# A change to a kernel

A Trainium2 kernel in Tile. Each change is traced through the code before it is run; then its result is given, and at the end why.

## The inputs

From the reference program:

~~~python
kernel_name = 'mk_adj_resnorm_d4_adj_64_d46c98'
~~~

The reference program's inputs, by name, type and shape:

~~~text
x: float32 [3327, 64]
adj: float32 [3327, 3327]
L0_gnn_W: float32 [64, 128]
L1_gnn_weight: float32 [64, 64]
L1_gnn_bias: float32 [64]
L2_gnn_W: float32 [128, 64]
L2_gnn_b: float32 [64]
L3_gnn_weight: float32 [64, 64]
L3_gnn_bias: float32 [64]
~~~

## The kernel

This version passes the check below. Parts that the changes do not touch are left out, as marked.

~~~python
from contextlib import ExitStack
import concourse.bass as bass
import concourse.tile as tile
from concourse import mybir
from concourse._compat import with_exitstack
from concourse.masks import make_identity
FP = mybir.dt.float32
BF = mybir.dt.bfloat16
I32 = mybir.dt.int32
U16 = mybir.dt.uint16
U8 = mybir.dt.uint8
AF = mybir.ActivationFunctionType
ALU = mybir.AluOpType
AX = mybir.AxisListType
PSUM = bass.MemoryType.PSUM
N = 3327
P = 128
NB = 26
NP = NB * P
D = 64
CH = 832
HC = CH // 2
NCH = NP // CH
ORDER = (0, 3, 1, 2)
GROUPS = {0: (0, 6), 3: (20, 26), 1: (6, 13), 2: (13, 20)}
ORDER2 = (2, 3, 1, 0)
GROUPS2 = {2: (13, 19), 3: (19, 26), 1: (7, 13), 0: (0, 7)}
GB = 7
PAIRS = [0, 1, 2, 3, 4, 5, 10, 11, 12, 6, 7, 8, 9]
EARLY = 9
LN_EPS = 1e-5
MIN_NORM = 1e-15
MAP_MIN = 1e-15
TANH_CLIP = 1.0 - 1e-5
N0 = 0.25
C1, C2, C3 = 0.666678, 0.39892487, 0.31451103
LN_SHIFT = 40
RSQRT_MAGIC = 1597463007.0
S_FAR = 60.0
F3 = -0.40563387
FD = -1.39663527
FB = 0.04357218
FG = 1.76325574
NEAR_SS = S_FAR * LN_EPS / (1.0 - S_FAR / D) if S_FAR < D else 1e30
MAX_NEIGH = 100
LATE_RANKS = 3
LATE_LAG = 2
# ... lines 48 to 56 left out
LATE_AT = 3
L3_ENGINES = "VSVVS"
BITS_AHEAD = 9
L3_FIRST = "VVSVSS"
L3_MADE = (6, 6, 7, 8, 9, 11, 13)
L3_LATER = 12
AHEAD3 = (4, 5)
L3_AMONG = {2: (1, 3, 5, 7, 9, 11, 12), 3: range(13)}
L3_LEFT = 16
L3_BESIDE = 12
LAST_PAIR = 3
# ... lines 68 to 82 left out
):
    nc = tc.nc
    const = ctx.enter_context(tc.tile_pool(name="const", bufs=1))
    nodes = ctx.enter_context(tc.tile_pool(name="nodes", bufs=1))
    small = ctx.enter_context(tc.tile_pool(name="small", bufs=2))
    adjp = ctx.enter_context(tc.tile_pool(name="adjp", bufs=4))
    yp = ctx.enter_context(tc.tile_pool(name="yp", bufs=2))
    w0 = const.tile([D, 2, D], FP, name="w0")
    nc.scalar.dma_start(out=w0, in_=w0t.rearrange("(t k) f -> k t f", t=2))
    ident = const.tile([P, P], FP, name="ident")
    make_identity(nc, ident)
    basis = const.tile([D, D], FP, name="basis")
# ... lines 95 to 101 left out
    def issue_after(ins, other):
        tc.add_manual_dep(
            ins.ins, other.ins.name,
            mybir.DependencyInfo(mybir.DependencyClass.NoSync, mybir.DependencyReason.DATA),
            reason="order",
        )
    def turn(t, dst, behind=None):
        m = const.tile([P, 2], FP, name="turn_m", bufs=2)[0 : t.shape[0], :]
        issued = nc.vector.tensor_reduce(m[:, 0:1], t, axis=AX.X, op=ALU.add)
        if behind is not None:
            issue_after(issued, behind)
        nc.vector.scalar_tensor_tensor(
            m[:, 1:2], m[:, 0:1], -0.125, t[:, 0:1], op0=ALU.mult, op1=ALU.add
        )
        nc.vector.tensor_scalar(m[:, 1:2], m[:, 1:2], 1.0 / 7, None, op0=ALU.mult)
        nc.vector.tensor_scalar(dst[:, 1:D], t[:, 1:D], m[:, 1:2], None, op0=ALU.add)
        return nc.vector.tensor_scalar(dst[:, 0:1], m[:, 0:1], 0.125, None, op0=ALU.mult)
    nc.vector.tensor_add(w0[:, 0, :], w0[:, 0, :], ident[0:D, 0:D])
    w0r = const.tile([D, 2, D], FP, name="w0r")
    for k in range(2):
        turned = turn(w0[:, k, :], w0r[:, k, :])
    w1s = const.tile([D, D], FP, name="w1s")
    w2s = const.tile([D, 2, D], FP, name="w2s")
    w3s = const.tile([D, D], FP, name="w3s")
    b2s = const.tile([1, D], FP, name="b2s")
    bias = {name: const.tile([P, 1, D], FP, name=f"bias_{name}") for name in ("b1", "b3")}
    def load_weights():
        nc.sync.dma_start(out=w1s, in_=w1)
        nc.sync.dma_start(out=w2s, in_=w2.rearrange("(t k) f -> k t f", t=2))
        nc.sync.dma_start(out=w3s, in_=w3)
        nc.sync.dma_start(out=b2s, in_=b2.partition_broadcast(1))
        nc.sync.dma_start(out=bias["b1"][:, 0, :], in_=b1.partition_broadcast(P))
        nc.sync.dma_start(out=bias["b3"][:, 0, :], in_=b3.partition_broadcast(P))
    sign = const.tile([P, 1], FP, name="sign")
# ... lines 136 to 138 left out
    exp_bias = const.tile([P, 1], FP, name="exp_bias")
    nc.gpsimd.memset(exp_bias, 0.5 * LN_SHIFT * 0.6931471805599453)
    ln_eps = const.tile([P, 1], FP, name="ln_eps")
    nc.gpsimd.memset(ln_eps, LN_EPS)
    far_bias = const.tile([P, 1], FP, name="far_bias")
    nc.gpsimd.memset(far_bias, FB - 0.5)
    tri = const.tile([P, P], BF, name="tri")
# ... lines 146 to 155 left out
    minus = const.tile([P, P], BF, name="minus")
    nc.gpsimd.memset(minus, -1.0)
    minus_last = const.tile([P, 1], FP, name="minus_last")
    last_bias = const.tile([P, 1], FP, name="last_bias")
# ... lines 160 to 165 left out
    nothing = const.tile([P, 1], FP, name="nothing")
    deg = const.tile([P, NB], FP, name="deg")
    ones = const.tile([P, 1], FP, name="ones")
    nc.gpsimd.memset(ones, 1.0)
    real = const.tile([P, NB], FP, name="real")
# ... lines 171 to 175 left out
    near = const.tile([P, NB], FP, name="near_nodes")
    n_near = const.tile([1, 1], I32, name="n_near")
    om = const.tile([P, NB], FP, name="om")
    scale1 = const.tile([P, NB], FP, name="scale1")
    scale2 = const.tile([P, NB], FP, name="scale2")
    w1r = const.tile([D, D], FP, name="w1r")
    wl1 = const.tile([P, D + 2], FP, name="wl1")
    wl2 = const.tile([P, 2 * D], FP, name="wl2")
    nc.gpsimd.memset(wl1, 0.0)
    nc.gpsimd.memset(wl2, 0.0)
    rank = nodes.tile([P, NCH - 1, NB, CH], U8, name="rank")
    xr = nodes.tile([P, NB, D], FP, name="xr")
    nc.gpsimd.memset(xr[:, :, 0:1], 0.0)
    sums = nodes.tile([P, NP], FP, name="sums")
    xu = nodes.tile([P, NB, D + 2], FP, name="xu")
    uw = nodes.tile([P, 2, NP], FP, name="uw")
    ut, wt = uw[:, 0, :], uw[:, 1, :]
    twice = nodes.tile([P, GB, 2, D], FP, name="twice")
    last_a = nodes.tile([P, CH], FP, name="last_a")
    last_more = nodes.tile([P, CH], U8, name="last_more")
    y_last = nodes.tile([P, GB, D], FP, name="y_last")
    ss_last = nodes.tile([P, GB], FP, name="ss_last")
# ... lines 198 to 200 left out
    def load_adj(c, jp, t=None):
        if isinstance(t, list):
            for k in range(2):
                nc.sync.dma_start(out=t[k], in_=adjt[c, 2 * jp + k])
            return t
        if t is None:
            t = adjp.tile([P, 2, CH], FP, name="adj", tag="adj")
        nc.sync.dma_start(out=t, in_=adjt[c, 2 * jp : 2 * jp + 2].rearrange("b p i -> p b i"))
        return t
    class Banks:
        def __init__(self, stack, name):
            self.pool = stack.enter_context(tc.tile_pool(name=name, bufs=1, space=PSUM))
            self.turns = [0, 1, 2]
        def pair(self, which=None):
            if which is None:
                which = self.turns.pop(0)
                self.turns.append(which)
            return self.pool.tile([P, 2, 512], FP, name=f"two{which}", tag=f"two{which}")
        def short(self):
            which = self.turns.pop(0)
            self.turns.insert(1, which)
            return self.pair(which)
        def one(self, which):
            return self.pool.tile([P, 512], FP, name=f"one{which}", tag=f"one{which}")
    def per_block(t, nb, width):
        if len(t.shape) == 3:
            t = t.rearrange("p t c -> p (t c)")
        return t[:, 0 : nb * width].rearrange("p (b f) -> p b f", f=width)
    def col(t, nb, width=D):
        return t[:, 0:nb].unsqueeze(2).to_broadcast([P, nb, width])
    def blocks_of(c, groups=GROUPS):
        return (*groups[c], groups[c][1] - groups[c][0])
    class Work:
        def __init__(self, nb, bank=None):
            self.nb, self.bank, self.tiles = nb, bank, {}
        def __call__(self, name):
            in_psum = ("root", "ss", "s", "a")
            if self.bank is None or name not in in_psum:
                if name not in self.tiles:
                    self.tiles[name] = small.tile([P, GB], FP, name=name, tag=name)
                return self.tiles[name][:, 0 : self.nb]
            k = GB * (D + in_psum.index(name))
            return self.bank[:, k : k + self.nb]
    def root_steps(v, work, result="root"):
        y, h = work("root"), work("part")
        r = y if result == "root" else work(result)
# ... lines 247 to 249 left out
        for step in range(3):
# ... lines 251 to 256 left out
            )
    def rsqrt(v, work, result="root"):
        y, h = work("root"), work("part")
        nc.vector.tensor_scalar(
            y.bitcast(I32), v.bitcast(I32), -0.5, RSQRT_MAGIC, op0=ALU.mult, op1=ALU.add
        )
        nc.vector.tensor_mul(h, v, y)
        nc.vector.tensor_mul(h, h, y)
        nc.vector.scalar_tensor_tensor(h, h, -10.0 / 3, h, op0=ALU.add, op1=ALU.mult)
        nc.vector.scalar_tensor_tensor(y, h, 5.0, y, op0=ALU.add, op1=ALU.mult)
        nc.vector.scalar_tensor_tensor(h, v, -27.0 / 1024, y, op0=ALU.mult, op1=ALU.mult)
        nc.vector.tensor_mul(h, h, y)
        r = y if result == "root" else work(result)
        nc.vector.scalar_tensor_tensor(r, h, 9.0 / 16, y, op0=ALU.add, op1=ALU.mult)
        return r
    def all_of(steps):
        while True:
            try:
                next(steps)
            except StopIteration as end:
                return end.value
    def step(steps, behind):
        issued = next(steps, None)
        if issued is None:
            return False
        if behind is not None:
            for ins in issued if isinstance(issued, list) else [issued]:
                issue_after(ins, behind)
        return True
    def sum_of_squares(y, nb, s, alone=False, sq=None, made=None):
        width = y.shape[2]
        if sq is None:
            sq = small.tile([P, GB, D], FP, name="sq", tag="sq", bufs=1)
        if alone:
            nc.vector.tensor_mul(sq[:, 0:nb, 0:width], y, y)
        else:
            squares = nc.scalar.activation(sq[:, 0:nb, 0:width], y, AF.Square)
            if made is not None:
                made.append(squares)
        return nc.vector.tensor_reduce(s, sq[:, 0:nb, 0:width], axis=AX.X, op=ALU.add)
    def variance(s, work):
        v = work("var")
        return v, nc.vector.tensor_scalar(v, s, 1.0 / D, LN_EPS, op0=ALU.mult, op1=ALU.add)
    def deviation(s, work):
        return rsqrt(variance(s, work)[0], work)
    def table_root(s, work, behind=None):
        y, h = work("root"), work("part")
        issued = nc.scalar.activation(y, s, AF.Abs_reciprocal_sqrt, bias=ln_eps, scale=1.0 / D)
        if behind is not None:
            issue_after(issued, behind)
        nc.vector.scalar_tensor_tensor(h, s, D * LN_EPS, y, op0=ALU.add, op1=ALU.mult)
        nc.vector.tensor_mul(h, h, y)
        nc.vector.scalar_tensor_tensor(y, h, -3.0 * D, y, op0=ALU.add, op1=ALU.mult)
        return y
    def table_norm(s, work):
        y, h = work("root"), work("part")
        nc.scalar.activation(y, s, AF.Abs_reciprocal_sqrt)
        nc.vector.tensor_mul(h, s, y)
        nc.vector.tensor_mul(h, h, y)
        nc.vector.scalar_tensor_tensor(h, h, -10.0 / 3, h, op0=ALU.add, op1=ALU.mult)
        nc.vector.scalar_tensor_tensor(y, h, 5.0, y, op0=ALU.add, op1=ALU.mult)
        return y
    def node_tile(name):
        return yp.tile([P, GB, D], FP, name=name, tag="y")
    def keep_sums(c, acc, row, both=False):
        for h in range(2):
            issued = (nc.vector.tensor_copy if both and h == 0 else nc.scalar.copy)(
                sums[row : row + D, bass.ds(c * CH + h * HC, HC)], acc[h * D : (h + 1) * D, 0:HC]
            )
            if h == 0:
                first = issued
        return first
    def halves(t):
        return t.rearrange("p (h c) -> p h c", h=2)
    def aggregate_pair(acc, x, a2, jp, first, last, behind=None):
        for k in (1, 0):
            a = a2[k] if isinstance(a2, list) else a2[:, k, :]
            for h in range(2):
                issued = nc.tensor.matmul(
                    acc[h * D : (h + 1) * D, 0:HC], lhsT=x[:, 2 * jp + k, 0:D],
                    rhs=a[:, bass.ts(h, HC)],
                    start=(first and k == 1), stop=(last and k == 0),
                )
                if behind is not None:
                    issue_after(issued, behind)
        return issued
    class Ranks:
        def __init__(self, rank, mp, masked):
            self.rank, self.mp, self.masked, self.after = rank, mp, masked, None
        def mask(self, jp, a2):
            mask = self.mp.tile([P, 2, CH], U16, name="mask", tag="m16").bitcast(BF)
            if isinstance(a2, list):
                for k, a in enumerate(a2):
                    issued = nc.vector.tensor_scalar(
                        mask[:, k, :], a, 0.0, None, op0=ALU.not_equal
                    )
            else:
                issued = nc.vector.tensor_scalar(mask, a2, 0.0, None, op0=ALU.not_equal)
            self.masked.append([self, jp, mask, False])
            carry(self.masked)
            return issued
    class Places:
        def __init__(self, banks):
            self.banks, self.turn = banks, 0
        def zero(self):
            t = self.free()
            self.turn = 2 - self.turn
            return t
        def one(self):
            return self.banks.pair(1)
        def free(self):
            return self.banks.pair(self.turn)
    def carry(masked):
        if not masked or masked[0][3]:
            return
        ranks, _, mask, _ = masked[0]
        masked[0][3] = True
        if ranks.after is not None:
            last = mask[P - 32 : P, 1, :]
            ranks.carried = nc.vector.scalar_tensor_tensor(
                halves(last), ranks.after[P - 32 : P, :, 0:HC], minus_last[P - 32 : P, :],
                halves(last), op0=ALU.mult, op1=ALU.add,
            )
    def count(masked, places, left=0, behind=None):
        issued = None
        while len(masked) > left:
# ... lines 383 to 415 left out
    def sums0(c, bank):
        b0, b1_, nb = blocks_of(c)
        last = c == ORDER[-1]
# ... lines 419 to 424 left out
        rd = small.tile([P, GB], FP, name="rd", tag="rd")
# ... lines 426 to 430 left out
        ss = ss_last[:, 0:nb] if last else Work(nb)("ss")
# ... lines 432 to 435 left out
        one, two = scale1[:, b0:b1_], scale2[:, b0:b1_]
# ... lines 437 to 440 left out
        return y, ss
    def features0(c, y, ss, work, aside=False):
        b0, b1_, nb = blocks_of(c)
        half, s, inverse, a = work("vn"), work("s"), work("var"), work("a")
# ... lines 445 to 473 left out
    def finish0(c, bank):
        y, ss = yield from sums0(c, bank)
        yield from features0(c, y, ss, Work(blocks_of(c)[2]), True)
    def transposes0(c, place, behind=None, aside=False, k0=0, k1=GB):
        b0, _, nb = blocks_of(c)
        k1 = min(k1, nb)
# ... lines 480 to 489 left out
    with ExitStack() as l0s:
        banks = Banks(l0s, "l0psum")
        l0 = l0s.enter_context(tc.tile_pool(name="l0", bufs=1))
        mp = l0s.enter_context(tc.tile_pool(name="l0m", bufs=L0_SPILL + 3))
        places = Places(banks)
        x0w = l0.tile([P, NB, D], FP, name="x0w")
# ... lines 496 to 509 left out
        def later_weights(behind):
            w1h = const.tile([D, D], FP, name="w1h")
            turn(w1s, w1h, behind)
            b1s = const.tile([P, D], FP, name="b1s")
# ... lines 514 to 533 left out
            for t in (w3s, bias["b3"][:, 0, :]):
                mean = const.tile([P, 1], FP, name="mean")[0 : t.shape[0], :]
# ... lines 536 to 538 left out
        def load_xt(cols):
            nc.sync.dma_start(out=ut[0:D, cols], in_=xt[:, cols])
# ... lines 541 to 545 left out
        masked, issued, counted, side = [], None, None, None
# ... lines 547 to 589 left out
        nearest = small.tile([P, 1], FP, name="nearest", tag="nearest")
# ... lines 591 to 594 left out
    def adj_pairs(there):
        for c in ORDER:
            for jp in PAIRS:
                yield c, jp, there.pop(0) if there else load_adj(c, jp)
    def finish1(c, y, work):
        in_steps = c != ORDER[-1]
        b0, b1_, nb = blocks_of(c)
        ss, v, vn = work("ss"), work("var"), work("vn")
# ... lines 603 to 614 left out
        v, _ = variance(ss, work)
# ... lines 616 to 619 left out
    def layer1_far(banks):
        with tc.tile_pool(name="l1w", bufs=1) as wp:
            def tile_p():
                return wp.tile([P, CH], FP, name="p", tag="p", bufs=4)
            def tile_s():
                return wp.tile([P, CH], FP, name="s", tag="s", bufs=L1_AHEAD + 3)
            def far_v(c, jb, after):
                v = banks.pair()
                for h in range(2):
                    rows = slice(h * D, (h + 1) * D)
                    issued = nc.tensor.matmul(
                        v[:, h, 0:HC], lhsT=wt[rows, bass.ts(jb, P)],
                        rhs=ut[rows, bass.ds(c * CH + h * HC, HC)], start=True, stop=True,
                    )
                    if after is not None:
                        issue_after(issued, after)
                return v[:, :, 0:HC], issued
            def far_factors(v, a, engine):
                p = tile_p()
                issued = nc.vector.scalar_tensor_tensor(
# ... lines 640 to 644 left out
                    def last():
                        return nc.vector.scalar_tensor_tensor(
                            halves(s), v, FG, halves(p), op0=ALU.add, op1=ALU.mult
                        )
# ... lines 649 to 653 left out
            def far_aggregate(jb, s, acc, first, last, after):
                for h in range(2):
                    issued = nc.tensor.matmul(
                        acc[h * D : (h + 1) * D, 0:HC], lhsT=xu[:, jb, 0:D],
                        rhs=s[:, bass.ts(h, HC)], start=first, stop=last,
                    )
                    if after is not None and h == 0:
                        issue_after(issued, after)
                return issued
            def keep1(c, acc):
                keep_sums(c, acc, D)
                last = c == ORDER[-1]
                for h in range(2) if last else range(1):
                    cols = bass.ds(c * CH + h * HC, HC) if last else bass.ts(c, CH)
                    (nc.vector if last else nc.gpsimd).tensor_mul(
                        sums[0:D, cols], sums[D : 2 * D, cols], ut[D : 2 * D, cols]
                    )
            def own1(c, bank, ks, after):
                b0, b1_, nb = blocks_of(c)
                for k in ks:
                    if k < nb:
                        issued = nc.tensor.matmul(
                            per_block(bank, nb, D)[:, k, :], lhsT=ut[0:D, bass.ts(b0 + k, P)],
                            rhs=w1r, start=True, stop=True,
                        )
                        issue_after(issued, after)
            def epilogue1(c, bank, which, after=None):
# ... lines 681 to 690 left out
                u = small.tile([P, GB], FP, name="u1", tag="u1")
# ... lines 692 to 694 left out
                z = wp.tile([P, GB, D], FP, name="z1", tag="z")[:, 0:nb, :]
# ... lines 696 to 710 left out
            pairs = adj_pairs(first_pairs)
            waiting, last, side, total, summed, kept = [], None, None, NCH * NB, None, {}
            for start in range(0, total + L1_AHEAD, L1_GROUP):
                group = range(start, start + L1_GROUP)
# ... lines 715 to 726 left out
                for i in group:
                    p_issued, next_last = None, None
                    if made:
# ... lines 730 to 732 left out
                        s, next_last, p_issued = far_factors(v, a, engine)
                        waiting.append((jb, s))
                    if last is not None:
                        issued = last()
# ... lines 737 to 761 left out
                for i in group:
# ... lines 763 to 765 left out
                    if j == 0:
                        acc = banks.one(n % 2)
                    summed = far_aggregate(*waiting.pop(0), acc, j == 0, j == NB - 1, v_issued)
                    if j == NB - 1:
                        keep1(ORDER[n], acc)
# ... lines 771 to 776 left out
    def layer1_near():
# ... lines 778 to 780 left out
        with tc.tile_pool(name="l1", bufs=1) as l1, tc.tile_pool(
            name="l1w", bufs=2
        ) as wp, tc.tile_pool(name="l1y", bufs=1) as yp, tc.tile_pool(
            name="l1pair", bufs=2, space=PSUM
        ) as pp, tc.tile_pool(name="l1acc", bufs=1, space=PSUM) as accp, tc.tile_pool(
            name="l1ep", bufs=2, space=PSUM
        ) as epp:
            xn = xu
            lden = l1.tile([D + 2, NP], FP, name="lden")
            rhs1, ld2 = ut[0 : D + 2, :], wt[0 : D + 2, :]
            for c in ORDER:
# ... lines 792 to 794 left out
                s = small.tile([P, GB], FP, name="s", tag="s")
# ... lines 796 to 800 left out
                xb = yp.tile([P, GB, D + 2], FP, name="xb", tag="m1")
# ... lines 802 to 804 left out
                for k0 in range(0, nb, 4):
                    kn = min(4, nb - k0)
                    cols = bass.ds((b0 + k0) * P, kn * P)
                    t1 = epp.tile([P, 512], FP, name="t1", tag="ep")
                    t2 = epp.tile([P, 512], FP, name="t2", tag="ep")
# ... lines 810 to 818 left out
            def pair_norms(c, jb, h):
                den = wp.tile([P, HC], FP, name="den", tag="den")
                d2 = wp.tile([P, HC], FP, name="d2", tag="d2")
                cols = bass.ds(c * CH + h * HC, HC)
                pd = pp.tile([P, 512], FP, name="pd", tag="pd")
                pn = pp.tile([P, 512], FP, name="pn", tag="pn")
# ... lines 825 to 832 left out
                p = wp.tile([P, HC], FP, name="p", tag="p")
                nc.gpsimd.tensor_mul(p, d2, den)
                q = wp.tile([P, HC], FP, name="q", tag="q")
                nc.scalar.activation(q, p, AF.Ln, scale=float(2.0**LN_SHIFT))
                return den, d2, p, q
            def pair_factors(den, d2, p, q):
                nc.scalar.activation(q, q, AF.Exp, bias=exp_bias, scale=-0.5)
                t = wp.tile([P, HC], FP, name="t", tag="t")
                nc.scalar.activation(t, q, AF.Square)
                nc.vector.tensor_mul(t, t, p)
                nc.vector.scalar_tensor_tensor(q, t, -3.0, q, op0=ALU.add, op1=ALU.mult)
                nc.vector.scalar_tensor_tensor(d2, d2, -0.5, q, op0=ALU.mult, op1=ALU.mult)
                nc.vector.tensor_scalar_min(den, d2, TANH_CLIP)
                return den, q, p, t
            def aggregate(jb, h, n, q, p, t, a, acc, first, last):
# ... lines 848 to 850 left out
                z = wp.tile([P, HC], FP, name="z", tag="z", bufs=1)
                nc.scalar.activation(z, n, AF.Square)
                s = wp.tile([P, HC], FP, name="s", tag="s")
# ... lines 854 to 857 left out
                near = wp.tile([P, HC], U8, name="near", tag="near")
# ... lines 859 to 865 left out
            def epilogue1(c):
# ... lines 867 to 870 left out
                pm = epp.tile([P, 512], FP, name="pm", tag="ep")
# ... lines 872 to 876 left out
                m = yp.tile([P, GB, D + 2], FP, name="m1", tag="m1")[:, 0:nb, :]
                nc.scalar.copy(m, pm)
                u = small.tile([P, GB], FP, name="u1", tag="u1")
                xm = small.tile([P, GB], FP, name="xm", tag="xm")
# ... lines 881 to 892 left out
                aggt = yp.tile([D, GB * P], FP, name="aggt", tag="xm")
                for k0 in range(0, nb, 4):
                    kn = min(4, nb - k0)
                    pt = epp.tile([P, 512], FP, name="pt", tag="ep")
# ... lines 897 to 899 left out
                pv = per_block(epp.tile([P, 512], FP, name="pv", tag="ep"), nb, D)
# ... lines 901 to 909 left out
            for c in ORDER:
                acc = accp.tile([P, 2, 512], FP, name="acc1", tag="acc")
# ... lines 912 to 931 left out
    def half_of(t, k):
        return t[:, bass.ts(k, 2 * CH)].rearrange("p (b i) -> p b i", b=2)
    def load_ahead2(more):
        def load(k, t):
            return load_adj(ORDER2[0], PAIRS[k], t)
        loaded = [load(k, half_of(*t)) for k, t in enumerate(((ut, 0), (wt, 0), (wt, 1)))]
        yield loaded
        places = [[more(2 * i + k) for k in range(2)] for i in range(4)]
        loaded += [load(3 + k, t) for k, t in enumerate((*places, half_of(ut, 1)))]
        yield
        loaded.append(load(8, half_of(ut, 0)))
    def begin2(banks, loading, loaded, behind):
        next(loading)
        acc = banks.pair(banks.turns[0])[:, 0, :]
        rows = last_rows([(c, rank[:, c]) for c in ORDER2 if c != LATE_RANKS])
        next(rows)
        for i in range(EARLY):
            aggregate_pair(acc, xr, loaded[i], PAIRS[i], i == 0, False, behind)
            if i == 0:
                all_of(loading)
        return acc, rows
    def layers_2_and_3(banks, acc, done, rows, there):
        with tc.tile_pool(name="l2m", bufs=10) as mp, tc.tile_pool(name="late", bufs=1) as late:
            parts = late.tile([P, NB, 3 * D], BF, name="parts")
            def prologue2(c, behind):
                b0, b1_, nb = blocks_of(c, GROUPS2)
                cols = bass.ds(b0 * P, nb * P)
                pt = banks.pair(2).rearrange("p t c -> p (t c)")
                for k in range(nb):
                    issued = nc.tensor.transpose(pt[0:D, bass.ts(k, P)], xr[:, b0 + k, :], ident)
                    issue_after(issued, behind)
                nc.scalar.copy(sums[0:D, cols], pt[0:D, 0 : nb * P])
                nc.gpsimd.memset(sums[0:1, cols], 1.0)
                x2 = twice[:, 0:nb, 0, :]
                m = small.tile([P, GB], FP, name="x2_m", tag="x2_m")
                xs = xr[:, b0:b1_, 1:D]
                issued = nc.vector.tensor_reduce(m[:, 0:nb], xs, axis=AX.X, op=ALU.add)
                if c == ORDER2[0]:
                    issue_after(issued, done)
                nc.vector.tensor_scalar(x2[:, :, 0], m[:, 0:nb], 0.125, None, op0=ALU.mult)
                nc.vector.tensor_scalar(m[:, 0:nb], m[:, 0:nb], -1.0 / 56, None, op0=ALU.mult)
                issued = nc.vector.tensor_tensor(x2[:, :, 1:D], xs, col(m, nb, D - 1), op=ALU.add)
                return x2, issued
            def epilogue2(c, x2, behind=None):
# ... lines 976 to 990 left out
                m = small.tile([P, GB], FP, name="ln_m", tag="ln_m")
# ... lines 992 to 994 left out
                aside.tensor_tensor(y, y, col(m, nb), op=ALU.subtract)
                nc.vector.tensor_scalar_max(ss, ss, 1e-24)
                r, k = (rsqrt(ss, work), 1.0) if alone else (table_norm(ss, work), 0.375)
                nc.vector.scalar_tensor_tensor(y, y, k, col(r, nb), op0=ALU.mult, op1=ALU.mult)
                aside.tensor_add(y, y, x2)
                ss = work("ss")
                summed.append(sum_of_squares(y, nb, ss, alone))
                r, k = (deviation(ss, work), 1.0) if alone else (table_root(ss, work), -0.5 / D)
                left = node_tile("left")
                copy = nc.vector.tensor_copy if alone else nc.scalar.copy
                for k0, k1 in ((0, 3), (3, nb)) if alone else ((0, nb),):
                    xs = x3[:, b0 + k0 : b0 + k1, :]
                    first = nc.vector.scalar_tensor_tensor(
                        xs, y[:, k0:k1, :], k, col(r[:, k0:k1], k1 - k0), op0=ALU.mult, op1=ALU.mult
                    )
                    if k0 > 0:
                        issue_after(first, issued)
                    hi, mid, lo = (parts[:, b0 + k0 : b0 + k1, bass.ts(i, D)] for i in range(3))
                    copy(hi, xs)
                    nc.vector.tensor_sub(left[:, k0:k1, :], xs, hi)
                    nc.vector.tensor_copy(mid, left[:, k0:k1, :])
                    issued = nc.vector.tensor_sub(lo, left[:, k0:k1, :], mid)
                xs = x3[:, b0:b1_, :]
                aside.tensor_tensor(
                    xs, xs, bias["b3"].to_broadcast([P, nb, D]), op=ALU.add
                )
                return issued
            acc3, begun, bits_of, bits_made, ranks_of = {}, set(), {}, [], {}
            summed = []
            def expand(behind=None):
                k = len(bits_made)
                if k >= len(pieces):
                    return False
                bits_made.append(k)
                c, jp = pieces[k]
                bits = mp.tile([P, 2, CH], U16, name="bits", tag="m16")
                src = last_rank if c == LATE_RANKS else rank[:, c]
                src = src[:, 2 * jp : 2 * jp + 2, :]
                bits_of[k] = bits
                engine = L3_FIRST[k] if k < len(L3_FIRST) else L3_ENGINES[k % len(L3_ENGINES)]
                if k in beside:
                    engine = "S"
                if engine == "S":
                    issued = nc.scalar.mul(bits, src, 128.0)
                else:
                    issued = nc.vector.tensor_scalar(bits, src, 128.0, None, op0=ALU.mult)
                if behind is not None:
                    issue_after(issued, behind[engine])
                    behind[engine] = issued
                elif engine == "V" and L3_LATER <= k < L3_LATER + BITS_AHEAD:
                    issue_after(issued, summed[1])
                return True
            def piece(k, behind=None):
                if not acc3:
                    for which in range(2):
                        two = banks.pair(which)
                        for half in range(2):
                            acc3[ORDER2[which + 2 * half]] = two[:, half, :]
                    last = {"V": ranks_of[LATE_RANKS].carried, "S": ranks_of[LATE_RANKS].made}
                    for _ in L3_FIRST:
                        expand(last)
                    step(late_rows, last["V"])
                    all_of(late_rows)
                while len(bits_made) < (L3_MADE[k] if k < len(L3_MADE) else k + BITS_AHEAD + 1):
                    if not expand():
                        break
                c, jp = pieces[k]
                bits, last = bits_of.pop(k), jp == LAST_PAIR
                for b in range(2):
                    for part in range(3):
                        for h in range(2):
                            issued = nc.tensor.matmul(
                                acc3[c][h * D : (h + 1) * D, 0:HC],
                                lhsT=parts[:, 2 * jp + b, bass.ts(part, D)],
                                rhs=bits[:, b, bass.ts(h, HC)].bitcast(BF),
                                start=(c not in begun and b == 0 and part == 0),
                                stop=(last and b == 1 and part == 2),
                            )
                            if behind is not None:
                                issue_after(issued, behind)
                begun.add(c)
                return issued
            def epilogue3(b0, b1_, bank, behind, made):
                nb = b1_ - b0
                pt = per_block(bank, nb, D)
                for k in range(nb):
                    issued = nc.tensor.matmul(
                        pt[:, k, :], lhsT=sums[0:D, bass.ts(b0 + k, P)], rhs=w3s,
                        start=True, stop=True,
                    )
                    if behind is not None:
                        issue_after(issued, behind)
                y = node_tile("y3")[:, 0:nb, :]
                nc.vector.scalar_tensor_tensor(
                    y, pt, float(2.0 ** (127 - MAX_NEIGH)), x3[:, b0:b1_, :],
                    op0=ALU.mult, op1=ALU.add,
                )
                work = Work(nb)
                ss = work("ss")
                o = adjp.tile([P, 2, CH], FP, name="o", tag="adj").rearrange("p t c -> p (t c)")
                o = o[:, 0 : 2 * GB * D].rearrange("p (b f) -> p b f", f=D)
                sum_of_squares(y, nb, ss, sq=o[:, GB : 2 * GB, :], made=made)
                yield
                r, o = table_root(ss, work, made[-1]), o[:, 0:nb, :]
                nc.vector.scalar_tensor_tensor(
                    o, y, -0.5 / D, col(r, nb), op0=ALU.mult, op1=ALU.mult
                )
                full = min(b1_, N // P)
                nc.sync.dma_start(
                    out=out[b0 * P : full * P, :].rearrange("(c p) d -> p c d", p=P),
                    in_=o[:, 0 : full - b0, :],
                )
                if full < b1_:
                    nc.sync.dma_start(out=out[full * P : N, :], in_=o[0 : N - full * P, nb - 1, :])
            pieces = [(c, jp) for jp in (7, 8, 9, 10, 11, 12, 4, 5, 6) for c in ORDER2]
            behind = sum(map(len, L3_AMONG.values()))
            pieces[0:behind] = sorted(pieces[0:behind], key=lambda piece: piece[0] == LATE_RANKS)
            pieces += [(c, jp) for c in ORDER2 for jp in (0, 1, 2, LAST_PAIR)]
            left3 = len(pieces) - 4 * NCH
            beside = range(left3 - L3_LEFT + BITS_AHEAD, left3 - L3_LEFT + BITS_AHEAD + L3_BESIDE)
            ahead = [half_of(wt, k) for k in range(2)] + [
                [mp.tile([P, CH], FP, name="a1", tag="m16") for _ in range(2)] for _ in range(2)
# ... lines 1117 to 1121 left out
            for n, c in enumerate(ORDER2):
# ... lines 1123 to 1131 left out
                for i, jp in enumerate(order):
# ... lines 1133 to 1143 left out
                    if ranks:
                        mask = ranks.mask(jp, a2)
                        for k3 in AHEAD3 if i == NB // 2 - 1 else ():
                            t = [mp.tile([P, CH], FP, name="a1", tag="m16") for _ in range(2)]
# ... lines 1148 to 1168 left out
            for n in range(NCH + 1):
                for i in range(4):
                    if n < NCH:
                        issued = piece(k)
                        k += 1
                    if n > 0 and i == (1 if n < NCH else 0):
                        b0, b1_, nb = blocks_of(ORDER2[n - 1], GROUPS2)
                        halves3 = ((b0, b0 + 3), (b0 + 3, b1_)) if n == NCH else ((b0, b1_),)
                        made, ends = [], []
                        for half, blocks in enumerate(halves3):
                            ends.append(epilogue3(
                                *blocks, banks.one((n + half) % 2), issued if n < NCH else None, made
# ... lines 1181 to 1184 left out
                if n < NCH:
                    keep_sums(ORDER2[n], acc3[ORDER2[n]], 0, True)
    some_near = nc.values_load(n_near[0:1, 0:1], min_val=0, max_val=NP)
    with tc.If(some_near == 0) as cmp:
        with ExitStack() as arm:
            banks = Banks(arm, "psum_far")
            layers_2_and_3(banks, *layer1_far(banks))
    with cmp.Else():
        done = layer1_near()
        with ExitStack() as arm:
            banks = Banks(arm, "psum_near")
            with tc.tile_pool(name="l2a_near", bufs=8) as more:
                loading = load_ahead2(lambda k: more.tile([P, CH], FP, name="ahead", tag="ahead"))
                acc, rows = begin2(banks, loading, next(loading), None)
            layers_2_and_3(banks, acc, done, rows, {})
def kernel(**inputs):
# ... lines 1201 to 1206 left out
    adj = _np.asarray(inputs["adj"])
# ... lines 1208 to 1225 left out
    for name, a in given.items():
        a = _np.ascontiguousarray(a)
        arrays[f"in_{name}_dram"] = a
        args.append(
            nc.dram_tensor(
# ... lines 1231 to 1233 left out
    args.append(nc.dram_tensor("out_0_dram", (N, D), FP, kind="ExternalOutput").ap())
# ... lines 1235 to 1239 left out
~~~

## The check

Each version is built for the chip and then run in the instruction-level simulator with its race detector on. The run must end, and the outputs must be finite and agree with the reference within bounds. A version can fail by a data race, a semaphore race, a deadlock, NaN or inf, wrong values, a read of memory that it has not written, or a refusal by the build. The simulator fills memory that was never written with NaN and refuses most reads of bytes that still belong to an earlier tile. Tile gives a tile its slot at its first write; tiles of one tag take their slots in the order in which the code first writes them, while other ready work may be reordered; a deadlock over slots is found when the kernel is built. The race detector takes semaphore waits and drains, with what follows from them, as order. Queue order serves between TensorE's matmuls and transposes, except in the row-tile case below; on another engine it does not order a compute instruction's write after an earlier compute instruction's read, whatever the distance. It also counts as data races, when nothing orders them, two engines on one PSUM bank and 32-partition quadrant, reads included; two matmuls from different row tiles of one tiling mode into one bank and quadrant; and two Pool instructions in which different Q7 cores both read or both write the same 16 partitions, the cores being counted from each operand's start partition. A wait on an engine's compute instruction covers its earlier compute instructions. Most reads of SBUF or PSUM bytes last written under another tensor's name are refused, padding included.

## Change 1, to the kernel above

~~~diff
--- before.py
+++ after.py
@@ -6,6 +6,7 @@
 from concourse.masks import make_identity
 FP = mybir.dt.float32
 BF = mybir.dt.bfloat16
+FR = mybir.dt.float32r
 I32 = mybir.dt.int32
 U16 = mybir.dt.uint16
 U8 = mybir.dt.uint8
@@ -43,6 +44,7 @@
 FG = 1.76325574
 NEAR_SS = S_FAR * LN_EPS / (1.0 - S_FAR / D) if S_FAR < D else 1e30
 MAX_NEIGH = 100
+LN2 = 0.6931471805599453
 LATE_RANKS = 3
 LATE_LAG = 2
 L0_SPILL = 6
@@ -55,16 +57,16 @@
 EPILOGUE1_AT = 7
 OWN2_AT = 10
 LATE_AT = 3
-L3_ENGINES = "VSVVS"
-BITS_AHEAD = 9
-L3_FIRST = "VVSVSS"
-L3_MADE = (6, 6, 7, 8, 9, 11, 13)
-L3_LATER = 12
+ORDER3 = (2, 1, 0, 3)
+EARLY3 = (7, 8, 9, 10, 11, 12, 4, 5, 6)
+LATE3 = (0, 1, 2, 3)
 AHEAD3 = (4, 5)
-L3_AMONG = {2: (1, 3, 5, 7, 9, 11, 12), 3: range(13)}
-L3_LEFT = 16
-L3_BESIDE = 12
-LAST_PAIR = 3
+L3_AMONG = {2: (1, 3, 5, 7, 9, 11, 12), 3: (2, 3, 4, 5, 6, 7, 8, 9, 10, 11)}
+L3_ENGINES = "SGSGSSGSGSSGSGSGSG" + "SGSGSG" + "SSSGSSSGSSSG" + "SG" * 8
+L3_FIRST = 2
+M16 = 9
+BITS_AHEAD = 2
+BITS_AHEAD_WIDE = 6
 @with_exitstack
 def four_gnn_layers_kernel(
     ctx: ExitStack,
@@ -122,13 +124,14 @@
         turned = turn(w0[:, k, :], w0r[:, k, :])
     w1s = const.tile([D, D], FP, name="w1s")
     w2s = const.tile([D, 2, D], FP, name="w2s")
-    w3s = const.tile([D, D], FP, name="w3s")
+    w3s = const.tile([P, D], FP, name="w3s")
     b2s = const.tile([1, D], FP, name="b2s")
     bias = {name: const.tile([P, 1, D], FP, name=f"bias_{name}") for name in ("b1", "b3")}
     def load_weights():
         nc.sync.dma_start(out=w1s, in_=w1)
         nc.sync.dma_start(out=w2s, in_=w2.rearrange("(t k) f -> k t f", t=2))
-        nc.sync.dma_start(out=w3s, in_=w3)
+        for h in range(2):
+            nc.sync.dma_start(out=w3s[h * D : (h + 1) * D, :], in_=w3)
         nc.sync.dma_start(out=b2s, in_=b2.partition_broadcast(1))
         nc.sync.dma_start(out=bias["b1"][:, 0, :], in_=b1.partition_broadcast(P))
         nc.sync.dma_start(out=bias["b3"][:, 0, :], in_=b3.partition_broadcast(P))
@@ -308,9 +311,20 @@
         nc.vector.tensor_mul(h, h, y)
         nc.vector.scalar_tensor_tensor(y, h, -3.0 * D, y, op0=ALU.add, op1=ALU.mult)
         return y
-    def table_norm(s, work):
+    def log_root(s, work, behind=None):
         y, h = work("root"), work("part")
-        nc.scalar.activation(y, s, AF.Abs_reciprocal_sqrt)
+        issued = nc.scalar.activation(h, s, AF.Ln, bias=ln_eps, scale=1.0 / D)
+        if behind is not None:
+            issue_after(issued, behind)
+        nc.scalar.activation(y, h, AF.Exp, scale=-0.5)
+        nc.vector.scalar_tensor_tensor(h, s, D * LN_EPS, y, op0=ALU.add, op1=ALU.mult)
+        nc.vector.tensor_mul(h, h, y)
+        nc.vector.scalar_tensor_tensor(y, h, -3.0 * D, y, op0=ALU.add, op1=ALU.mult)
+        return y
+    def log_norm(s, work):
+        y, h = work("root"), work("part")
+        nc.scalar.activation(h, s, AF.Ln)
+        nc.scalar.activation(y, h, AF.Exp, scale=-0.5)
         nc.vector.tensor_mul(h, s, y)
         nc.vector.tensor_mul(h, h, y)
         nc.vector.scalar_tensor_tensor(h, h, -10.0 / 3, h, op0=ALU.add, op1=ALU.mult)
@@ -951,8 +965,8 @@
                 all_of(loading)
         return acc, rows
     def layers_2_and_3(banks, acc, done, rows, there):
-        with tc.tile_pool(name="l2m", bufs=10) as mp, tc.tile_pool(name="late", bufs=1) as late:
-            parts = late.tile([P, NB, 3 * D], BF, name="parts")
+        with tc.tile_pool(name="l2m", bufs=M16) as mp, tc.tile_pool(name="late", bufs=1) as late:
+            parts = late.tile([P, NB, 2 * D], FR, name="parts")
             def prologue2(c, behind):
                 b0, b1_, nb = blocks_of(c, GROUPS2)
                 cols = bass.ds(b0 * P, nb * P)
@@ -994,13 +1008,12 @@
                 aside = nc.vector if alone else nc.gpsimd
                 aside.tensor_tensor(y, y, col(m, nb), op=ALU.subtract)
                 nc.vector.tensor_scalar_max(ss, ss, 1e-24)
-                r, k = (rsqrt(ss, work), 1.0) if alone else (table_norm(ss, work), 0.375)
+                r, k = (rsqrt(ss, work), 1.0) if alone else (log_norm(ss, work), 0.375)
                 nc.vector.scalar_tensor_tensor(y, y, k, col(r, nb), op0=ALU.mult, op1=ALU.mult)
                 aside.tensor_add(y, y, x2)
                 ss = work("ss")
                 summed.append(sum_of_squares(y, nb, ss, alone))
-                r, k = (deviation(ss, work), 1.0) if alone else (table_root(ss, work), -0.5 / D)
-                left = node_tile("left")
+                r, k = (deviation(ss, work), 1.0) if alone else (log_root(ss, work), -0.5 / D)
                 copy = nc.vector.tensor_copy if alone else nc.scalar.copy
                 for k0, k1 in ((0, 3), (3, nb)) if alone else ((0, nb),):
                     xs = x3[:, b0 + k0 : b0 + k1, :]
@@ -1009,77 +1022,108 @@
                     )
                     if k0 > 0:
                         issue_after(first, issued)
-                    hi, mid, lo = (parts[:, b0 + k0 : b0 + k1, bass.ts(i, D)] for i in range(3))
+                    hi, lo = (parts[:, b0 + k0 : b0 + k1, bass.ts(i, D)] for i in range(2))
                     copy(hi, xs)
-                    nc.vector.tensor_sub(left[:, k0:k1, :], xs, hi)
-                    nc.vector.tensor_copy(mid, left[:, k0:k1, :])
-                    issued = nc.vector.tensor_sub(lo, left[:, k0:k1, :], mid)
+                    issued = nc.vector.tensor_sub(lo, xs, hi.bitcast(FP))
                 xs = x3[:, b0:b1_, :]
                 aside.tensor_tensor(
                     xs, xs, bias["b3"].to_broadcast([P, nb, D]), op=ALU.add
                 )
                 return issued
-            acc3, begun, bits_of, bits_made, ranks_of = {}, set(), {}, [], {}
+            acc3, begun, bits_of, bits_made, ranks_of, issued3 = {}, set(), {}, [], {}, []
             summed = []
+            held = {"m16": [], "adj": []}
+            def free(tag, count):
+                owners, bufs = held[tag], {"m16": M16, "adj": 4}[tag]
+                turns = range(len(owners) - bufs, len(owners) - bufs + count)
+                return all(t < 0 or owners[t] < len(issued3) for t in turns)
+            def hold(tag, k):
+                held[tag].append(k)
             def expand(behind=None):
                 k = len(bits_made)
                 if k >= len(pieces):
                     return False
+                c, jp = pieces[k]
+                engine = L3_ENGINES[k]
+                whole = k >= wide and free("adj", 1)
+                narrow = (engine == "G") + 2 * (not whole)
+                if narrow and not free("m16", narrow):
+                    return False
                 bits_made.append(k)
-                c, jp = pieces[k]
-                bits = mp.tile([P, 2, CH], U16, name="bits", tag="m16")
                 src = last_rank if c == LATE_RANKS else rank[:, c]
                 src = src[:, 2 * jp : 2 * jp + 2, :]
-                bits_of[k] = bits
-                engine = L3_FIRST[k] if k < len(L3_FIRST) else L3_ENGINES[k % len(L3_ENGINES)]
-                if k in beside:
-                    engine = "S"
-                if engine == "S":
-                    issued = nc.scalar.mul(bits, src, 128.0)
+                if engine == "G":
+                    exponents = mp.tile([P, 2, CH], U16, name="exponents", tag="m16")
+                    hold("m16", k)
+                    issued = nc.vector.tensor_scalar(exponents, src, 128.0, None, op0=ALU.mult)
+                    if behind is not None:
+                        issue_after(issued, behind[engine])
+                        behind[engine] = issued
+                if whole:
+                    t = adjp.tile([P, 2, CH], FR, name="bits", tag="adj")
+                    hold("adj", k)
+                    made = [(t, slice(0, 2))]
+                    bits_of[k] = [t[:, b, :] for b in range(2)]
                 else:
-                    issued = nc.vector.tensor_scalar(bits, src, 128.0, None, op0=ALU.mult)
-                if behind is not None:
-                    issue_after(issued, behind[engine])
-                    behind[engine] = issued
-                elif engine == "V" and L3_LATER <= k < L3_LATER + BITS_AHEAD:
-                    issue_after(issued, summed[1])
+                    bits_of[k] = [mp.tile([P, CH], FR, name="bits", tag="m16") for _ in range(2)]
+                    hold("m16", k), hold("m16", k)
+                    made = [(t, b) for b, t in enumerate(bits_of[k])]
+                for t, b in made:
+                    if engine == "G":
+                        nc.gpsimd.tensor_copy(t, exponents[:, b, :].bitcast(BF))
+                    else:
+                        issued = nc.scalar.activation(
+                            t, src[:, b, :], AF.Exp, bias=-127.0 * LN2, scale=LN2
+                        )
+                        if behind is not None:
+                            issue_after(issued, behind[engine])
+                            behind[engine] = issued
                 return True
             def piece(k, behind=None):
                 if not acc3:
                     for which in range(2):
                         two = banks.pair(which)
-                        for half in range(2):
-                            acc3[ORDER2[which + 2 * half]] = two[:, half, :]
-                    last = {"V": ranks_of[LATE_RANKS].carried, "S": ranks_of[LATE_RANKS].made}
-                    for _ in L3_FIRST:
+                        acc3[ORDER3[which]] = [two[:, h, :] for h in range(2)]
+                    last = {"G": ranks_of[LATE_RANKS].carried, "S": ranks_of[LATE_RANKS].made}
+                    held["m16"] += [1] * 2 * len(AHEAD3)
+                    for _ in range(L3_FIRST):
                         expand(last)
-                    step(late_rows, last["V"])
+                    step(late_rows, last["G"])
                     all_of(late_rows)
-                while len(bits_made) < (L3_MADE[k] if k < len(L3_MADE) else k + BITS_AHEAD + 1):
+                while len(bits_made) < k + 1 + (BITS_AHEAD_WIDE if k >= wide else BITS_AHEAD):
                     if not expand():
                         break
                 c, jp = pieces[k]
-                bits, last = bits_of.pop(k), jp == LAST_PAIR
+                if c not in acc3:
+                    acc3[c] = [banks.one(h) for h in range(2)] if c == ORDER3[2] else [
+                        banks.pair(2)[:, h, :] for h in range(2)
+                    ]
+                bits, last = bits_of.pop(k), jp == LATE3[-1]
                 for b in range(2):
-                    for part in range(3):
-                        for h in range(2):
-                            issued = nc.tensor.matmul(
-                                acc3[c][h * D : (h + 1) * D, 0:HC],
-                                lhsT=parts[:, 2 * jp + b, bass.ts(part, D)],
-                                rhs=bits[:, b, bass.ts(h, HC)].bitcast(BF),
-                                start=(c not in begun and b == 0 and part == 0),
-                                stop=(last and b == 1 and part == 2),
-                            )
-                            if behind is not None:
-                                issue_after(issued, behind)
+                    for h in range(2):
+                        issued = nc.tensor.matmul(
+                            acc3[c][h][:, 0:HC],
+                            lhsT=parts[:, 2 * jp + b, :],
+                            rhs=bits[b][:, bass.ts(h, HC)],
+                            start=(c not in begun and b == 0),
+                            stop=(last and b == 1),
+                        )
+                        if behind is not None:
+                            issue_after(issued, behind)
                 begun.add(c)
+                issued3.append(k)
                 return issued
+            def keep_sums3(c):
+                for h in range(2):
+                    (nc.scalar.copy if h else nc.vector.tensor_copy)(
+                        sums[:, bass.ds(c * CH + h * HC, HC)], acc3[c][h][:, 0:HC]
+                    )
             def epilogue3(b0, b1_, bank, behind, made):
                 nb = b1_ - b0
                 pt = per_block(bank, nb, D)
                 for k in range(nb):
                     issued = nc.tensor.matmul(
-                        pt[:, k, :], lhsT=sums[0:D, bass.ts(b0 + k, P)], rhs=w3s,
+                        pt[:, k, :], lhsT=sums[:, bass.ts(b0 + k, P)], rhs=w3s,
                         start=True, stop=True,
                     )
                     if behind is not None:
@@ -1091,11 +1135,12 @@
                 )
                 work = Work(nb)
                 ss = work("ss")
+                held["adj"].append(-1)
                 o = adjp.tile([P, 2, CH], FP, name="o", tag="adj").rearrange("p t c -> p (t c)")
                 o = o[:, 0 : 2 * GB * D].rearrange("p (b f) -> p b f", f=D)
                 sum_of_squares(y, nb, ss, sq=o[:, GB : 2 * GB, :], made=made)
                 yield
-                r, o = table_root(ss, work, made[-1]), o[:, 0:nb, :]
+                r, o = log_root(ss, work, made[-1]), o[:, 0:nb, :]
                 nc.vector.scalar_tensor_tensor(
                     o, y, -0.5 / D, col(r, nb), op0=ALU.mult, op1=ALU.mult
                 )
@@ -1106,12 +1151,11 @@
                 )
                 if full < b1_:
                     nc.sync.dma_start(out=out[full * P : N, :], in_=o[0 : N - full * P, nb - 1, :])
-            pieces = [(c, jp) for jp in (7, 8, 9, 10, 11, 12, 4, 5, 6) for c in ORDER2]
-            behind = sum(map(len, L3_AMONG.values()))
-            pieces[0:behind] = sorted(pieces[0:behind], key=lambda piece: piece[0] == LATE_RANKS)
-            pieces += [(c, jp) for c in ORDER2 for jp in (0, 1, 2, LAST_PAIR)]
-            left3 = len(pieces) - 4 * NCH
-            beside = range(left3 - L3_LEFT + BITS_AHEAD, left3 - L3_LEFT + BITS_AHEAD + L3_BESIDE)
+            early, wide = ORDER3[0:2], sum(map(len, L3_AMONG.values()))
+            pieces = [(c, jp) for jp in EARLY3 for c in early]
+            pieces += [(c, jp) for c in ORDER3[2:] for jp in EARLY3]
+            left3 = len(pieces)
+            pieces += [(c, jp) for c in ORDER3 for jp in LATE3]
             ahead = [half_of(wt, k) for k in range(2)] + [
                 [mp.tile([P, CH], FP, name="a1", tag="m16") for _ in range(2)] for _ in range(2)
             ]
@@ -1167,23 +1211,24 @@
                 piece(k)
                 k += 1
             for n in range(NCH + 1):
-                for i in range(4):
+                for i in range(len(LATE3)):
                     if n < NCH:
                         issued = piece(k)
                         k += 1
                     if n > 0 and i == (1 if n < NCH else 0):
-                        b0, b1_, nb = blocks_of(ORDER2[n - 1], GROUPS2)
+                        c = ORDER3[n - 1]
+                        b0, b1_, nb = blocks_of(c, GROUPS2)
                         halves3 = ((b0, b0 + 3), (b0 + 3, b1_)) if n == NCH else ((b0, b1_),)
                         made, ends = [], []
                         for half, blocks in enumerate(halves3):
                             ends.append(epilogue3(
-                                *blocks, banks.one((n + half) % 2), issued if n < NCH else None, made
+                                *blocks, acc3[c][half], issued if n < NCH else None, made
                             ))
                             next(ends[-1])
                         for end in ends:
                             all_of(end)
                 if n < NCH:
-                    keep_sums(ORDER2[n], acc3[ORDER2[n]], 0, True)
+                    keep_sums3(ORDER3[n])
     some_near = nc.values_load(n_near[0:1, 0:1], min_val=0, max_val=NP)
     with tc.If(some_near == 0) as cmp:
         with ExitStack() as arm:
~~~

### Trace

1. The hunks in order.
   - Constants: `FR`, `LN2`, `ORDER3`, `EARLY3`, `LATE3`, new `L3_AMONG`, `L3_ENGINES`, `L3_FIRST = 2`, `M16 = 9`, two look-ahead depths. `L3_MADE`, `L3_LATER`, `L3_LEFT`, `L3_BESIDE` and `LAST_PAIR` go.
   - `w3s` grows from 64 to 128 partitions, loaded by two DMAs.
   - `table_norm` becomes `log_norm`; `log_root` is added, both with Ln and Exp.
   - `l2m` has 9 slots; `parts` is `[P, NB, 128]` FR.
   - `epilogue2` writes `hi` and `lo`; `left` goes.
   - `expand` makes FR bits in tag `m16` or `adj`, with `held` and `free` as accounts.
   - `piece` uses two banks a chunk, `pair(0)`, `pair(1)`, `one(0)`/`one(1)`, `pair(2)`, and 128 output partitions.
   - `keep_sums3` writes all partitions of `sums`; `epilogue3` contracts over 128 and takes its bank from `acc3`.
   - The piece list and the final loop follow `ORDER3`.

2. Space. `parts` was 26·192·2 = 9984 bytes a partition and is 26·128·4 = 13312, so +3328. One `m16` slot is 2·832·2 = 3328 bytes, and an FR `[P, CH]` tile is 832·4 = 3328. Ten slots become nine, −3328. The net is zero. `w3s` costs the same 256 bytes a partition. The `adj` slot of 6656 bytes also fits FR `[P, 2, CH]`.

3. Piece list. `L3_AMONG` counts 7 + 10 = 17, so `wide` is 17. `pieces` holds 9·2 = 18, then 9·2 = 18, giving `left3 = 36`, then 16, in all 52. `L3_ENGINES` is 18 + 6 + 12 + 16 = 52 letters. Index 51 is the last one read.

4. Does some piece find no bits at `bits_of.pop(k)`? `held["m16"] += [1] * 4` first.
   - Piece 0: `expand` k=0 is "S", takes 2, length 6. k=1 is "G", takes 3; `turns` are −3..−1, so it is allowed, length 9. k=2 asks for turns 0, 1 with owner 1 against `len(issued3)` 0: refused, and the loop breaks. Bits 0 exist.
   - Piece 1: owner 1 < 1 is false, refused. Bits 1 exist.
   - Piece 2: length of `issued3` is 2. k=2 takes turns 0, 1; k=3 takes turns 2, 3, 4 (owners 1, 1, 0); k=4 takes turns 5, 6 (owners 0, 1). All pass.
   - In general, when `bits_made` equals k, every owner is below k and `issued3` has k entries, so `expand` cannot refuse piece k. The −1 entries always pass.

5. Can the slots of `adj` lock? From k=17 `whole` tiles go there. At piece 17 the limit is 17+1+6 = 24: at most four whole tiles can be held before earlier pieces issue, and the rest fall to `m16` or are refused. `epilogue3` takes `o` without asking `free`. Its slot may belong to bits of a later piece. That piece's bits, and those of every lower piece, were written earlier in tag order, and its matmuls do not need `o`. So the slot comes free and no cycle closes.

6. `m16` with nine slots during layer 2: the masks and their consumption lie in `count` and in the left-out loop body. What prints is that the first expansion takes 5 slots beside the 4 `a1` tiles, where the old one took 6 beside 4, so it fills the pool in the same way. The left-out lines decide the masks' own margin.

7. PSUM. `pair(0..2)` are six banks and `one0`, `one1` two: eight, the whole buffer. Chunks 2 and 1 open at piece 0, chunk 0 at piece 18, chunk 3 at piece 27. Could `epilogue2` of the last group ask for `one` or `pair(2)` after chunk 0 or 3 holds it? Late pieces need that group's `parts`, so this would lock. The order of that call is in the left-out lines; no printed line puts it behind piece 18. It stays open.

8. Accumulation flags. Each `acc3[c][h]` is its own bank, so `start=(c not in begun and b == 0)` fires once a bank; the Trainium skill says a first matmul clears bits over its whole 2 KiB bank, and here nothing else lives there. `stop` falls on jp 3, b 1. The output is 128×416 fp32 = 1664 bytes, inside one bank.

9. Are all `parts` there? EARLY3 is jp 4 to 12, blocks 8 to 25. GROUPS2 0 is blocks 0 to 6 and is last, touching jp 0 to 3 only. Tile orders reads behind these writes.

10. Value of the bits. "G" makes the u16 pattern r·128, read as bf16: 2^(r−127), and 0 at r=0. "S" makes exp(r·ln2 − 127·ln2), the same number within table error. At r=0 it gives about 2^−127, times 2^27 in the epilogue: 2^−100, nothing. The two forms may meet in one sum, as both mean the same weight. The Trainium skill gives `exp` at most some 187 ULP, about 1e-5 relative.

11. Is the operand `bias=-127.0 * LN2` legal? Every other nonzero bias printed (`exp_bias`, `ln_eps`) is a filled tile, so a float here is new among the printed lines. The Trainium skill says bias and scale may be immediates or `[128,1]` pointers, so the instruction allows it. Whether the builder wants a registered constant is not shown. This is the riskiest operand.

12. FR operands. `hi` is written by `copy` as FR; `lo` is `xs - hi.bitcast(FP)`, written as FR; bits are written by ACT or Pool as FR. Both matmul inputs are FR from producers of that dtype. Pool touches SBUF only. The stationary operand has 128 columns `hi|lo`, so rows 0–63 and 64–127 of the output are the two sums, and `w3s` stacked twice adds them. The algebra closes.

13. Order of outputs. Group 2 is blocks 13–18, columns 1664–2431, in chunk 2. Group 1 is 896–1663, in chunk 1 (832–1663). Group 0 is 0–895, chunks 0 and 1. Group 3 is 2432–3327, chunks 2 and 3. ORDER3 = 2, 1, 0, 3 has each chunk kept before its reader. `keep_sums3` writes all 128 rows, so no row of `sums` carries layer 2 leftovers into `lhsT`.

14. Last trip, n=4: halves (19, 22) and (22, 26). The first has full 22. The second has full 25: three blocks by the first DMA, then `o[0:127, 3, :]` into rows 3200–3326. nb ≤ 7 gives 448 ≤ 512 columns in the `acc3` bank, rewritten after `keep_sums3` read it; it is the same tile, so Tile orders it.

15. Norms. `log_norm`: h = s·y², y(h(h−10/3)+5)·0.375, the cubic correction. `log_root`: ((s+Dε)y²−3D)y·(−0.5/D), one Newton step. The inputs of Ln are at least 1e-24 or ε, so no NaN. `h` is read by Exp before it is overwritten.

16. Removed names. `L3_LEFT`, `LAST_PAIR` and the rest have no printed use left. The `behind` keys are "G" and "S", both defined from `carried` (Vector) and `made`; `step(late_rows, last["G"])` keeps the Vector anchor.

17. Weighing. No printed line fails: accounts, banks, columns and bytes close. Ranked risks: the float bias at build time, then a slot lock through left-out layer 2 lines, then precision. The riskiest new access is the FR bits in the shared `adj` and `m16` slots. The forecast is a pass, with notable doubt over the bias.

Verdict before the run: it passes the check (chance of passing: 58 in 100).

### Result

The version deadlocked.

~~~text
DeadlockException: Deadlock detected!
Tile two2_4131 (needed by I-4133, InstMatmult from kernel.py::1104) is waiting for a slot of tag 'two2' (without tag= or offset=, a tile's tag is its name) of pool 'psum_far' (bufs=1); all of that tag's slots are held by two2_4130.
Tile bits_4136 (needed by I-4137, InstActivation from kernel.py::1075) is waiting for a slot of tag 'adj' of pool 'adjp' (bufs=4); all of that tag's slots are held by bits_4084, bits_4106, bits_4122, bits_4128.
Tile bits_4168 (needed by I-4170, InstActivation from kernel.py::1075) is waiting for a slot of tag 'm16' of pool 'l2m' (bufs=9); all of that tag's slots are held by bits_4090, bits_4091, bits_4098, bits_4099, bits_4114, bits_4115, bits_4144, bits_4145, exponents_4160.
If the tiles on a line above must be live at the same time, raise bufs= for their tag or give some of them another tag.
  line 1280, in kernel: with _tile.TileContext(nc) as tc:
~~~

## Trying a fix

The first line of the message names two consecutive tiles, `two2_4130` and `two2_4131`, of a tag with `bufs=1`. In `piece`, the change's `banks.pair(2)[:, h, :] for h in range(2)` calls `pair` once per `h`. Chunk 3 opens at piece 27: its `h` 0 matmul writes the first tile, its `h` 1 matmul needs the second. The first tile must still receive chunk 3's later pieces, and bits of some of them wait for slots that bits already made keep until their `h` 1 matmuls issue, so the slot never comes free. The `adj` and `m16` lines belong to the same lock: the `h` 1 matmuls cannot issue, so look-ahead bits keep their slots. Step 7 counted one `pair(2)` tile. A repair needs one allocation with two bank views, as `pair(which)` has in the same function. Another buffer would exceed the eight banks already counted. `banks.one(h)` uses two distinct tags and is sound.

~~~diff
--- before.py
+++ after.py
@@ -1096,7 +1096,9 @@
                 c, jp = pieces[k]
                 if c not in acc3:
-                    acc3[c] = [banks.one(h) for h in range(2)] if c == ORDER3[2] else [
-                        banks.pair(2)[:, h, :] for h in range(2)
-                    ]
+                    if c == ORDER3[2]:
+                        acc3[c] = [banks.one(h) for h in range(2)]
+                    else:
+                        two = banks.pair(2)
+                        acc3[c] = [two[:, h, :] for h in range(2)]
                 bits, last = bits_of.pop(k), jp == LATE3[-1]
                 for b in range(2):
~~~

Chunk 3 now owns one two-bank tile, so both halves of piece 27 can issue and the bits behind them are released in piece order. PSUM stays at eight banks and no SBUF byte is added. The remaining risks were hidden by the build failure: a slot cycle among `o` and the bits in `adj`, a race in the final epilogues, or precision of the FR sums. None shows in the printed accounts, so a pass is more likely than not. Chance of passing: 72 in 100.

The patched version passed the check.

The run confirms the cause: with one `pair(2)` call the build completes, and the check's races, slots and values pass; the patched version was not run on a chip. The patch cures the fault and gives up no part of the change and no overlap: chunk 3 keeps two banks, chunk 0 keeps `banks.one(h)`, and no order is added. The `adj` and `m16` waits needed no edit of their own. No other printed place allocates one `bufs=1` tag twice in this way.

## Why change 1 failed

The deciding rule is that each call of `pair` makes a new tile, and a tag with `bufs=1` can hold only one that is still in use. It comes from `return self.pool.tile(...)` and `bufs=1` in `Banks`, and from the message. Before the change, `piece` called `banks.pair(which)` once for each of two tags and took both halves from that tile, and the accumulators of layer 3 did not use `pair(2)`.

On a chip. The build stops while the instructions are being ordered, so no program exists and nothing reaches a chip.

The trace in hindsight. Step 7 missed the fault. Its sum, "`pair(0..2)` are six banks and `one0`, `one1` two: eight", is right for the pool, but it let chunk 3 open at piece 27 as if both halves came from one `pair(2)` tile, without counting the calls. Lines above in the same function, `two = banks.pair(which)` followed by `two[:, half, :]` or `two[:, h, :]`, show the single-call form. Step 7 did raise a lock on `pair(2)`, but from `epilogue2`, a different cause. Step 8's "Each `acc3[c][h]` is its own bank" is not refuted: what was missed is that chunk 3's two views were halves of two tiles. Step 17's "No printed line fails" rests on that omission and is false. Step 10 takes 187 ULP as a bound for every `exp` here, but the Trainium skill's page on activation LUTs computes it over [-10, 10]. At r=0 the argument is about -88, outside that range, so the bound does not follow.

Steps 4 and 5 found no cycle in `m16` or `adj`; the message lists both tags, but the patched version passes with those accounts unchanged. Step 11's doubt about `bias=-127.0 * LN2` was not borne out: the patched version keeps it.

To carry over. When a change takes several views of a pool tile, in a comprehension, a loop or separate statements, count how often the allocating call runs and compare that with the tag's `bufs` for tiles that stay live together.
